# A change to a kernel

A Trainium2 kernel in raw Bass. Each change is traced through the code before it is run; then its result is given, and at the end why.

## The inputs

The reference program's inputs, by name, type and shape:

~~~text
x: float32 [16, 256, 256]
ctx_768: float32 [16, 120, 192]
mask_BxS_bf1: bool [16, 256]
mask_BxS2_bf1: bool [16, 120]
L0_xattn_Wq: float32 [256, 512]
L0_xattn_Wk: float32 [192, 512]
L0_xattn_Wv: float32 [192, 512]
L0_xattn_Wo: float32 [512, 256]
L0_xattn_bo: float32 [256]
L0_ffn_weight: float32 [256, 256]
L0_ffn_bias: float32 [256]
L1_xattn_w_q: float32 [256, 256]
L1_xattn_b_q: float32 [256]
L1_xattn_w_k: float32 [192, 256]
L1_xattn_b_k: float32 [256]
L1_xattn_w_v: float32 [192, 256]
L1_xattn_b_v: float32 [256]
L1_xattn_w_o: float32 [256, 256]
L1_xattn_b_o: float32 [256]
L1_ffn_gate_w: float32 [16, 256]
L1_ffn_expert_w: float32 [16, 256, 256]
L1_ffn_expert_b: float32 [16, 256]
L2_xattn_Wq: float32 [256, 1024]
L2_xattn_Wk: float32 [192, 1024]
L2_xattn_Wv: float32 [192, 1024]
L2_xattn_Wout: float32 [1024, 256]
L2_xattn_bout: float32 [256]
L2_ffn_ternary_weight: int32 [256, 256]
L2_ffn_bias: float32 [256]
L2_ffn_act_scale: float32 []
L3_xattn_Wq: float32 [256, 128]
L3_xattn_Wk: float32 [192, 128]
L3_xattn_Wv: float32 [192, 256]
L3_xattn_W_film_in: float32 [256, 512]
L3_xattn_b_film_in: float32 [512]
L3_xattn_W_film_out: float32 [256, 512]
L3_xattn_b_film_out: float32 [512]
L3_xattn_g_norm_in: float32 [256]
L3_xattn_b_norm_in: float32 [256]
L3_xattn_g_norm_out: float32 [256]
L3_xattn_b_norm_out: float32 [256]
L3_xattn_g_ffn: float32 [256]
L3_xattn_b_ffn: float32 [256]
L3_xattn_W1: float32 [256, 1024]
L3_xattn_b1: float32 [1024]
L3_xattn_W2: float32 [1024, 256]
L3_xattn_b2: float32 [256]
L3_xattn_log_dt: float32 [256]
L3_xattn_A_re: float32 [256, 64]
L3_xattn_A_im: float32 [256, 64]
L3_xattn_C_re: float32 [256, 64]
L3_xattn_C_im: float32 [256, 64]
L3_xattn_D_skip: float32 [256]
L3_xattn_mod_gate: float32 []
L3_ffn_Wr: float32 [8, 256]
L3_ffn_Wqkv: float32 [8, 256, 384]
L3_ffn_Wo: float32 [8, 128, 256]
~~~

## The kernel

This version passes the check below. Parts that the changes do not touch are left out, as marked.

~~~python
from contextlib import ExitStack
import numpy as np
import concourse.bass as bass
from concourse import mybir
F32 = mybir.dt.float32
BF16 = mybir.dt.bfloat16
F32R = mybir.dt.float32r
I32 = mybir.dt.int32
U32 = mybir.dt.uint32
U8 = mybir.dt.uint8
ALU = mybir.AluOpType
ACT = mybir.ActivationFunctionType
AX = mybir.AxisListType
P = 128
B, S, D = 16, 256, 256
NCTX, DC = 120, 192
LANES = S // P
TILES = B * LANES
DK = D // P
CP = DC // 2
# ... lines 21 to 24 left out
        self.sem, self.base = sem, 0
    def count(self, n):
        return self.base + n + 1
class Chain:
    def __init__(self, eng, sem):
        self.eng, self.sem, self.n = eng, sem, 0
    def restart(self):
        if self.n:
            self.eng.sem_clear(self.sem)
        self.n = 0
    def restart_always(self):
        self.eng.sem_clear(self.sem)
        self.n = 0
    def link(self, instruction):
        self.n += 1
        instruction.then_inc(self.sem, 1)
        self.eng.wait_ge(self.sem, self.n)
# ... lines 42 to 49 left out
class Whole:
    def __init__(self, nc, io, ctx):
        self.nc, self.io = nc, io
        self.x_res = ctx.enter_context(nc.sbuf_tensor("x_res", [P, TILES + 1, D], F32))
        self.ident = ctx.enter_context(nc.sbuf_tensor("ident", [P, P], F32))
        self.ident16 = ctx.enter_context(nc.sbuf_tensor("ident16", [P, P], BF16))
        self.ones = ctx.enter_context(nc.sbuf_tensor("ones", [P, P], F32))
# ... lines 57 to 59 left out
        self.mean_var = ctx.enter_context(nc.sbuf_tensor("mean_var", [P, LANES, 2], F32))
        self.rstd = ctx.enter_context(nc.sbuf_tensor("rstd", [P, LANES], F32))
        self.psum = ctx.enter_context(nc.psum_tensor("psum", [P, 8, 512], F32))
# ... lines 63 to 69 left out
    def lane(self, s):
        return self.psum[:, 4 * s:4 * s + 4, :]
    def advance(self, **events):
        for name, n in events.items():
            self.counters[name].base += n
LOOKED_BACK = ("x_updated", "kv_ready", "exped", "attn_ready", "gated_used", "prob_t_psum", "prob_t_ready",
               "prob_t_ready2", "film_out_ready", "xn_kept", "xn_t_psum", "gather_psum", "gather_kept", "rope_kept")
def load_x(nc, w):
    loaded = w.counter("inputs_loaded")
    for name in LOOKED_BACK:
        w.counter(name).base = 1
    with nc.Block() as block:
        @block.sync
        def _(sp):
# ... lines 84 to 90 left out
            sp.dma_start(w.ident[:, :], w.io["ident"]).then_inc(loaded.sem, 16)
            sp.wait_ge(loaded.sem, 16 * 5)
        @block.vector
        def _(dve):
            dve.memset(w.ones[:, :], 1.0)
            dve.memset(w.x_res[:, TILES, :], 0.0)
# ... lines 97 to 99 left out
            dve.tensor_copy(w.ident16[:, :], w.ident[:, :])
    loaded.base += 16 * 5
def store_x(nc, w, out):
    stored = w.counter("output_stored")
    with nc.Block() as block:
        @block.sync
        def _(sp):
            out_tiles = out.rearrange("b (l p) d -> p (b l) d", p=P)
            step = TILES // 4
            for c in range(4):
                sp.dma_start(out_tiles[:, c * step:(c + 1) * step, :],
                             w.x_res[:, c * step:(c + 1) * step, :]).then_inc(stored.sem, 16)
            sp.wait_ge(stored.sem, 16 * 4)
def layernorm_stats(dve, w, chain, u, s):
    chain.link(dve.bn_stats(w.stats[:, s, :], w.x_res[:, u, :]))
    dve.bn_aggr(w.mean_var[:, s, :], w.stats[:, s, :]).then_inc(w.counter("stats_ready").sem, 1)
def layernorm_rstd(pool, w, chain, u, s):
    pool.wait_ge(w.counter("stats_ready").sem, w.counter("stats_ready").count(u))
    chain.link(pool.tensor_tensor(w.rstd[:, s:s + 1], w.mean_var[:, s, 1:2], w.eps[:, 0:1], ALU.add))
    pool.tensor_tensor(w.rstd[:, s:s + 1], w.rstd[:, s:s + 1], w.neg_half[:, 0:1],
                       ALU.pow).then_inc(w.counter("rstd_ready").sem, 1)
def layernorm_apply(dve, w, xn, u, s):
    dve.wait_ge(w.counter("rstd_ready").sem, w.counter("rstd_ready").count(u))
    return dve.tensor_scalar(xn, w.x_res[:, u, :], w.mean_var[:, s, 0:1], w.rstd[:, s:s + 1],
                             ALU.subtract, ALU.mult)
def transpose_tile(pe, w, xn, bank, ident):
    for k in range(DK):
        last = pe.transpose(bank[:, k * P:(k + 1) * P], xn[:, k * P:(k + 1) * P], ident)
    return last
def attention_stage(tag, heads, dim, q_w, k_w, v_w, o_w, o_b, q_b=None, k_b=None, v_b=None):
    pad = max(dim, 32)
    inner = heads * pad
    parts = inner // P
    per = P // pad
    scale = float(dim) ** -0.5
    def stage(nc, w, ctx):
        io = w.io
        def sb(name, shape, dt=F32):
            return ctx.enter_context(nc.sbuf_tensor(f"{tag}_{name}", shape, dt))
        wq = sb("wq", [P, DK, inner])
# ... lines 140 to 161 stand in the diff
        loaded = w.counter("weights_loaded")
        loads = []
        if padded:
            for k in range(DK):
                loads.append((wq[:, k, :].rearrange("p (h e) -> p h e", e=pad)[:, :, 0:dim],
                              io[q_w][k * P:(k + 1) * P, :].rearrange("p (h e) -> p h e", e=dim)))
            for k in range(2):
                for dst, src in ((wk, io[k_w]), (wv, io[v_w])):
                    loads.append((dst[:, k, :].rearrange("p (h e) -> p h e", e=pad)[:, :, 0:dim],
                                  src[k * CP:(k + 1) * CP, :].rearrange("p (h e) -> p h e", e=dim)))
            for r in range(per):
                loads.append((wo[r * pad:r * pad + dim, :, :],
                              io[o_w].rearrange("(k r e) n -> r e k n", r=per, e=dim)[r]))
        else:
            loads.append((wq[:, :, :], io[q_w].rearrange("(k p) n -> p k n", p=P)))
            loads.append((wk[:, :, :], io[k_w].rearrange("(k p) n -> p k n", p=CP)))
            loads.append((wv[:, :, :], io[v_w].rearrange("(k p) n -> p k n", p=CP)))
            loads.append((wo[:, :, :], io[o_w].rearrange("(k p) n -> p k n", p=P)))
        if biased:
            for r in range(per):
# ... lines 182 to 203 stand in the diff
                if padded:
                    sp.wait_ge(cleared.sem, cleared.count(0))
                for dst, src in loads:
                    sp.dma_start(dst, src).then_inc(loaded.sem, 16)
                sp.wait_ge(loaded.sem, all_loaded)
            @block.gpsimd
            def _(pool):
                chain = Chain(pool, w.chains["pool"])
                if padded:
                    for t in (wq, wk, wv, wo):
                        pool.memset(t[:, :, :], 0.0)
                    for t in (bq, bk):
# ... lines 216 to 378 stand in the diff
    def stage(nc, w, ctx):
        io = w.io
        def sb(name, shape, dt=F32):
            return ctx.enter_context(nc.sbuf_tensor(f"{tag}_{name}", shape, dt))
        w_t = sb("w_t", [P, DK, D], BF16)
        w_scale = sb("w_scale", [P, D])
        bias = sb("bias", [P, D])
        prepare(nc, w, sb, w_t, w_scale, bias)
        xn = sb("xn", [P, LANES, D])
        x_scale = sb("x_scale", [P, LANES])
        x_inv = sb("x_inv", [P, LANES])
        x_q = sb("x_q", [P, LANES, D], BF16)
        x_qt = sb("x_qt", [P, LANES, DK, P], BF16)
        x_bias = sb("x_bias", [P, LANES, D])
        scaled = sb("scaled", [P, LANES, D])
        sig = w.counter
        xn_ready, xn_t_psum, xn_t_ready = sig("xn_ready"), sig("xn_t_psum"), sig("xn_t_ready")
        out_psum, x_updated, x_biased = sig("out_psum"), sig("x_updated"), sig("x_biased")
        with nc.Block() as block:
            @block.gpsimd
            def _(pool):
                chain = Chain(pool, w.chains["pool"])
                with pool.Fori(0, B) as i:
                    for s in range(LANES):
                        layernorm_rstd(pool, w, chain, i * LANES + s, s)
                    chain.restart()
                    for s in range(LANES):
                        u = i * LANES + s
                        pool.wait_ge(x_updated.sem, x_updated.count(i * LANES - 1))
                        pool.tensor_tensor(x_bias[:, s, :], w.x_res[:, u, :], bias[:, :],
                                           ALU.add).then_inc(x_biased.sem, 1)
            @block.vector
            def _(dve):
                chain = Chain(dve, w.chains["dve"])
                with dve.Fori(0, B) as i:
                    for s in range(LANES):
                        layernorm_stats(dve, w, chain, i * LANES + s, s)
                    for s in range(LANES):
                        u = i * LANES + s
                        chain.link(layernorm_apply(dve, w, xn[:, s, :], u, s))
                        if per_token:
                            chain.link(dve.tensor_reduce(x_scale[:, s:s + 1], xn[:, s, :], AX.X, ALU.max,
# ... lines 421 to 423 left out
                            chain.link(dve.reciprocal(x_inv[:, s:s + 1], x_scale[:, s:s + 1]))
# ... lines 425 to 432 left out
                        dve.tensor_scalar(x_q[:, s, :], xn[:, s, :], 127.0, None,
                                          ALU.min).then_inc(xn_ready.sem, 1)
                    for s in range(LANES):
                        u = i * LANES + s
                        dve.wait_ge(out_psum.sem, out_psum.count(u))
# ... lines 438 to 447 left out
                        dve.engine_nop().then_inc(x_updated.sem, 1)
                    chain.restart()
            @block.scalar
            def _(act):
                with act.Fori(0, B) as i:
                    for s in range(LANES):
                        u = i * LANES + s
                        act.wait_ge(xn_t_psum.sem, xn_t_psum.count(u))
                        act.activation(x_qt[:, s, :, :],
                                       w.lane(s)[:, 0, 0:P].bitcast(BF16).rearrange("p (k t) -> p k t", t=P),
                                       ACT.Copy).then_inc(xn_t_ready.sem, 1)
            @block.tensor
            def _(pe):
                with pe.Fori(0, B) as i:
                    for s in range(LANES):
                        pe.wait_ge(xn_ready.sem, xn_ready.count(i * LANES + s))
                        transpose_tile(pe, w, x_q[:, s, :], w.lane(s)[:, 0, 0:P].bitcast(BF16),
                                       w.ident16[:, :]).then_inc(xn_t_psum.sem, 1)
                    for s in range(LANES):
                        u = i * LANES + s
                        pe.wait_ge(xn_t_ready.sem, xn_t_ready.count(u))
# ... lines 469 to 471 left out
                        last.then_inc(out_psum.sem, 1)
# ... lines 473 to 476 left out
def prepare_int8(nc, w, sb, w_t, w_scale, bias):
# ... lines 478 to 484 left out
    with nc.Block() as block:
        @block.sync
        def _(sp):
            sp.dma_start(weight[:, :, :], w.io["L0_ffn_weight"].rearrange("(m p) n -> p m n", p=P)
                         ).then_inc(loaded.sem, 16)
            sp.dma_start(bias[:, :], w.io["L0_ffn_bias"].partition_broadcast(P)).then_inc(loaded.sem, 16)
            sp.wait_ge(loaded.sem, all_loaded)
        @block.vector
        def _(dve):
# ... lines 494 to 506 left out
            dve.engine_nop().then_inc(quantised.sem, 1)
# ... lines 508 to 524 left out
    loaded.base = all_loaded
    w.advance(w_quantised=1, w_turned=1)
def prepare_ternary(nc, w, sb, w_t, w_scale, bias):
# ... lines 528 to 530 left out
    with nc.Block() as block:
        @block.sync
        def _(sp):
            sp.dma_start(weight[:, :, :], w.io["ternary_t"].rearrange("(k p) n -> p k n", p=P)
                         ).then_inc(loaded.sem, 16)
            sp.dma_start(bias[:, :], w.io["L2_ffn_bias"].partition_broadcast(P)).then_inc(loaded.sem, 16)
            sp.dma_start(w_scale[:, 0:1], w.io["act_scale"].partition_broadcast(P)).then_inc(loaded.sem, 16)
# ... lines 538 to 546 left out
    loaded.base = all_loaded
EXPERTS = 16
PAIRS = EXPERTS // 2
def experts_stage(nc, w, ctx):
    io = w.io
    def sb(name, shape, dt=F32):
        return ctx.enter_context(nc.sbuf_tensor(f"moe_{name}", shape, dt))
# ... lines 554 to 560 left out
    ones_r = sb("ones_r", [2, P], F32R)
    is_low = sb("is_low", [2, 1])
    iota = sb("iota", [P, EXPERTS])
    xn = sb("xn", [P, LANES, D])
    xn_t = sb("xn_t", [P, LANES, DK, P])
    xn_high = sb("xn_high", [P, LANES, DK, P], F32R)
    xn_low = sb("xn_low", [P, LANES, DK, P], F32R)
    top = sb("top", [P, LANES])
    e = sb("e", [P, LANES, EXPERTS])
    total = sb("total", [P, LANES])
# ... lines 571 to 579 left out
    sig = w.counter
# ... lines 581 to 585 left out
    xn_ready, xn_t_psum, xn_t_ready = sig("xn_ready"), sig("xn_t_psum"), sig("xn_t_ready")
    parts_ready = sig("xn_parts_ready")
    gate_psum, shifted, exped = sig("scores_psum"), sig("shifted"), sig("exped")
# ... lines 589 to 591 left out
    with nc.Block() as block:
        @block.sync
        def _(sp):
            sp.dma_start(gate[:, :, :], io["gate_t"].rearrange("(k p) e -> p k e", p=P)).then_inc(loaded.sem, 16)
            sp.dma_start(iota[:, :], io["iota"][0:EXPERTS].partition_broadcast(P)).then_inc(loaded.sem, 16)
# ... lines 597 to 605 left out
        def _(pool):
            chain = Chain(pool, w.chains["pool"])
            def prepare(u, s):
                layernorm_rstd(pool, w, chain, u, s)
                pool.wait_ge(xn_t_ready.sem, xn_t_ready.count(u))
                pool.tensor_tensor(xn_low[:, s, :, :], xn_t[:, s, :, :], xn_high[:, s, :, :].bitcast(F32),
                                   ALU.subtract).then_inc(parts_ready.sem, 1)
# ... lines 613 to 619 left out
        def _(dve):
            chain = Chain(dve, w.chains["dve"])
            dve.wait_ge(loaded.sem, few_loaded)
            def shift(u, s):
# ... lines 624 to 626 left out
                dve.tensor_scalar(e[:, s, :], logits, top[:, s:s + 1], None, ALU.subtract
                                  ).then_inc(shifted.sem, 1)
            def pick_two(u, s):
                dve.wait_ge(exped.sem, exped.count(u))
# ... lines 631 to 656 left out
            layernorm_apply(dve, w, xn[:, 0, :], 0, 0).then_inc(xn_ready.sem, 1)
# ... lines 658 to 665 left out
            with dve.Fori(0, B) as i:
                chain.restart_always()
                for s in range(LANES):
                    u = i * LANES + s
                    for p in range(PAIRS):
# ... lines 671 to 673 left out
                        if p == NORM_AT:
                            layernorm_apply(dve, w, xn[:, 1 - s, :], u + 1, 1 - s).then_inc(xn_ready.sem, 1)
# ... lines 676 to 719 left out
        def _(pe):
            def normalised(u, s):
# ... lines 722 to 755 left out
    loaded.base = few_loaded
# ... lines 757 to 759 left out
    w.advance(expert_psum=TILES * PAIRS, gated_ready=TILES * PAIRS, gated_used=TILES * PAIRS,
              we_high_ready=CUTS, we_low_ready=CUTS, expert_bias_ready=1)
def global_attention_stage(nc, w, ctx):
    heads, dim = 8, 128
    inner = heads * dim
# ... lines 765 to 767 left out
    TURN = 4
    NORM_AT, TURN_AT, QUERY_AT = 2, 3, 5
    io = w.io
    def sb(name, shape, dt=F32):
        return ctx.enter_context(nc.sbuf_tensor(f"global_{name}", shape, dt))
    KEYS = B * NCTX
    KT = KEYS // P
    k_t = sb("k_t", [P, heads, KEYS])
    v = sb("v", [P, KT, inner])
    sig = w.counter
    loaded, projected, copied = sig("weights_loaded"), sig("kv_ready"), sig("kv_copied")
    with ExitStack() as once, nc.Block() as block:
        wk = once.enter_context(nc.sbuf_tensor("global_wk", [CP, 2, inner], F32))
        wv = once.enter_context(nc.sbuf_tensor("global_wv", [CP, 2, inner], F32))
        ctx_t = once.enter_context(nc.sbuf_tensor("global_ctx_t", [CP, 2, KEYS], F32))
# ... lines 783 to 821 left out
    loaded.base = all_loaded
    w.advance(kv_ready=len(groups), kv_copied=(len(groups) + 1) // 2, kv_copied2=len(groups) // 2)
    wq = sb("wq", [P, DK, inner])
    wo = sb("wo", [P, heads, D])
    xn = sb("xn", [P, D])
    xn_t = sb("xn_t", [P, DK, P])
    q_t = sb("q_t", [P, heads, P])
    top = sb("top", [P, chunks])
    bias = sb("bias", [P, 2])
    part_sum = sb("part_sum", [P, heads, chunks])
    inverse = sb("inverse", [P, 2])
    prob = sb("prob", [P, 2, KEYS])
    prob_t = sb("prob_t", [P, 2, TURN, P])
    attn_t = sb("attn_t", [P, 2, P])
    all_loaded = loaded.base + 32
    turns = [list(range(t * TURN, min((t + 1) * TURN, KT))) for t in range(chunks)]
    xn_ready, xn_t_psum, xn_t_ready = sig("xn_ready"), sig("xn_t_psum"), sig("xn_t_ready")
    q_psum, q_ready = sig("q_psum"), sig("q_ready")
    scores_psum, bias_ready, exped = sig("scores_psum"), sig("shifted"), sig("exped")
    prob_t_psum, even_ready, odd_ready = sig("prob_t_psum"), sig("prob_t_ready"), sig("prob_t_ready2")
    attn_psum, attn_ready = sig("attn_psum"), sig("attn_ready")
    out_psum, x_updated = sig("out_psum"), sig("x_updated")
    with nc.Block() as block:
# ... lines 845 to 857 left out
        def _(dve):
            chain = Chain(dve, w.chains["dve"])
            dve.wait_ge(loaded.sem, all_loaded)
            def maximum(n, h):
                for c in range(chunks):
                    dve.wait_ge(scores_psum.sem, scores_psum.count(n * chunks + c))
                    ins = dve.tensor_reduce(top[:, c:c + 1], w.psum[:, c, 0:chunk], AX.X, ALU.max)
# ... lines 865 to 868 left out
            def turn(n, t):
                dve.wait_ge(prob_t_psum.sem, prob_t_psum.count(n * chunks + t))
                size = len(turns[t])
                dve.tensor_copy(prob_t[:, t % 2, 0:size, :],
                                w.psum[:, 4 + t % 2, 0:size * P].rearrange("p (k t) -> p k t", t=P)
                                ).then_inc((odd_ready if t % 2 else even_ready).sem, 1)
# ... lines 875 to 915 left out
        def _(act):
            act.wait_ge(loaded.sem, all_loaded)
            def exponential(n, h):
                act.wait_ge(bias_ready.sem, bias_ready.count(n))
                for c in range(chunks):
                    act.activation(prob[:, h % 2, c * chunk:(c + 1) * chunk], w.psum[:, c, 0:chunk], ACT.Exp,
                                   bias=bias[:, h % 2:h % 2 + 1], scale=scale,
                                   accum_out=part_sum[:, h % heads, c:c + 1]).then_inc(exped.sem, 1)
            def normalised(u):
# ... lines 925 to 941 left out
        def _(pe):
            pe.wait_ge(loaded.sem, all_loaded)
            def scores(n, h, first=False):
# ... lines 945 to 949 left out
            def turn(n, h, t):
                if t == 0:
                    pe.wait_ge(exped.sem, exped.count(n * chunks + chunks - 1))
                ready = odd_ready if t % 2 else even_ready
                pe.wait_ge(ready.sem, ready.count(n * 2 + t // 2 - 1))
                for j, kt in enumerate(turns[t]):
                    last = pe.transpose(w.psum[:, 4 + t % 2, j * P:(j + 1) * P],
                                        prob[:, h % 2, kt * P:(kt + 1) * P], w.ident[:, :])
                last.then_inc(prob_t_psum.sem, 1)
# ... lines 959 to 974 left out
            def normalised(u):
# ... lines 976 to 1019 left out
    loaded.base = all_loaded
    n_heads = TILES * heads
    w.advance(**{name: TILES + 1 for name in ("stats_ready", "rstd_ready", "xn_ready", "xn_t_psum", "xn_t_ready")})
    w.advance(q_psum=2 * TILES + 2, q_ready=2 * TILES + 2, shifted=n_heads + 1)
    w.advance(scores_psum=(n_heads + 1) * chunks, exped=(n_heads + 1) * chunks)
    w.advance(**{name: n_heads for name in ("attn_psum", "attn_ready", "out_psum", "x_updated")})
    w.advance(prob_t_psum=n_heads * chunks, prob_t_ready=n_heads * 2, prob_t_ready2=n_heads * 2)
# ... lines 1027 to 1039 left out
FREQ = 2 * S
GROUP = P // SEQ_A
TWO_PI = 6.283185
def spectral_kernel(nc, w, ctx):
    io = w.io
    def keep(name, shape):
        return ctx.enter_context(nc.sbuf_tensor(f"ssm_{name}", shape, F32))
    by_cos, by_sin, by_last = (keep(n, [P, DK, D]) for n in ("by_cos", "by_sin", "by_last"))
    sig = w.counter
# ... lines 1049 to 1052 left out
    with ExitStack() as once, nc.Block() as block:
        def sb(name, shape):
            return once.enter_context(nc.sbuf_tensor(f"ssm_{name}", shape, F32))
# ... lines 1056 to 1059 left out
        r, turn, tan, cos, sin, half = (sb(n, [P, D]) for n in ("r", "turn", "tan", "cos", "sin", "half"))
# ... lines 1061 to 1082 left out
        def _(act):
# ... lines 1084 to 1091 left out
            for n, t in enumerate((sin, cos, half)):
                ins = act.activation(t[:, :], angle[:, n, :], ACT.Sin, scale=TWO_PI)
# ... lines 1094 to 1188 left out
    loaded.base = all_loaded
    gathered.base += 16 * GROUP
    w.advance(ssm_dve=4, ssm_act=7, states_made=1, lag_psum=1, lag_copied=1, spectra_psum=1)
    return by_cos, by_sin, by_last
def selective_stage(nc, w, ctx):
    heads, dim, top_k = 4, 32, 32
# ... lines 1195 to 1197 left out
    io = w.io
    by_cos, by_sin, by_last = spectral_kernel(nc, w, ctx)
    def sb(name, shape, dt=F32):
        return ctx.enter_context(nc.sbuf_tensor(f"sel_{name}", shape, dt))
    wq = sb("wq", [P, DK, heads * dim])
    wk = sb("wk", [CP, 2, heads * dim])
    wv = sb("wv", [CP, 2, D])
# ... lines 1205 to 1208 left out
    is_low = sb("is_low", [2, 1])
    ones_r = sb("ones_r", [2, P], F32R)
    rows = {n: sb(n, [P, D]) for n in ("g_norm_in", "b_norm_in", "g_ffn", "b_ffn", "g_norm_out", "b_norm_out",
# ... lines 1212 to 1222 left out
    ctx_t = sb("ctx_t", [CP, 2, B, NCTX])
    ctx_b = sb("ctx_b", [CP, 2, NCTX])
    k_t = sb("k_t", [P, NCTX])
    v = sb("v", [NCTX, D])
    xl_t = sb("xl_t", [P, DK, LANES, P])
    q_t = sb("q_t", [P, LANES, P])
    score = sb("score", [P, heads, LANES, NCTX])
    rest = sb("rest", [P, heads, LANES, NCTX])
    top = sb("top", [P, heads, LANES])
    best = sb("best", [P, heads, LANES, 8])
    total = sb("total", [P, heads, LANES])
# ... lines 1234 to 1250 left out
    sig = w.counter
    loaded = sig("weights_loaded")
    film_b_ready, spec_ready = sig("film_b_ready"), sig("spec_ready")
    loads = [(wq[:, :, :], io["L3_xattn_Wq"].rearrange("(k p) n -> p k n", p=P)),
# ... lines 1255 to 1307 left out
    with nc.allow_non_contiguous_dma(reason="biases by partition"), nc.Block() as block:
# ... lines 1309 to 1320 left out
                    pool.tensor_copy(ctx_b[:, :, :], ctx_t[:, :, i, :]).then_inc(c_["ctx_copied"].sem, 1)
# ... lines 1322 to 1345 left out
        def _(dve):
# ... lines 1347 to 1359 left out
            def stats(half, i, which, x):
                st, mean_var, _ = norms[half]
                for s in range(LANES):
                    ins = dve.bn_stats(st[:, s, :], x(s))
# ... lines 1364 to 1386 left out
                    dve.tensor_copy(v[:, :], w.psum[0:NCTX, 0, P:P + D]).then_inc(c_["kv_copied"].sem, 1)
# ... lines 1388 to 1390 left out
                        "p (l t) -> p l t", t=P)).then_inc(c_["q_ready"].sem, 1)
# ... lines 1392 to 1414 left out
                    dve.engine_nop().then_inc(c_["shifted"].sem, 1)
# ... lines 1416 to 1475 left out
                    dve.tensor_tensor(tiles, tiles, y[:, :, :], ALU.add).then_inc(c_["x_updated"].sem, 1)
# ... lines 1477 to 1491 left out
                                   scale=scale).then_inc(c_["exped"].sem, 1)
# ... lines 1493 to 1534 left out
                    last.then_inc(c_["kv_ready"].sem, 1)
# ... lines 1536 to 1547 left out
                    last.then_inc(c_["q_psum"].sem, 1)
# ... lines 1549 to 1556 left out
                    last.then_inc(c_["scores_psum"].sem, 1)
# ... lines 1558 to 1621 left out
    loaded.base = all_loaded
    w.advance(**{name: B for name in once})
    w.advance(film_b_ready=1, spec_ready=2 * B, film_out_ready=B, hid_psum=4 * B, hid_ready=4 * B, stats_a=2 * B, rstd_a=2 * B, stats_b=2 * B,
              rstd_b=2 * B)
def chosen_attention_stage(nc, w, ctx):
# ... lines 1627 to 1629 left out
    GROUPS = 2
    io = w.io
    N = B * slots
    def sb(name, shape, dt=F32):
        return ctx.enter_context(nc.sbuf_tensor(f"cho_{name}", shape, dt))
# ... lines 1635 to 1639 left out
    wo = sb("wo", [P, experts, D])
# ... lines 1641 to 1650 left out
    xn = sb("xn", [P, LANES, D])
    xn_t = sb("xn_t", [P, LANES, DK, P])
# ... lines 1653 to 1656 left out
    sig = w.counter
    loaded = sig("weights_loaded")
    loads = [(wr[:, :, :], io["wr_t"].rearrange("(k p) e -> p k e", p=P))]
# ... lines 1660 to 1666 left out
    xn_ready, xn_t_psum, xn_t_ready = sig("xn_ready"), sig("xn_t_psum"), sig("xn_t_ready")
    gate_psum, exped = sig("scores_psum"), sig("exped")
# ... lines 1669 to 1758 left out
    loaded.base = all_loaded
    w.advance(choice_step=3, choice_turned=3)
# ... lines 1761 to 1805 left out
    w.advance(xn_kept=B, hot_ready=TILES, gather_psum=B, gather_kept=2 * B, rope_kept=2 * B)
# ... lines 1807 to 1852 left out
    w.advance(qkv_psum=experts, half_swapped=2 * experts, qkv_kept=experts, v_kept=experts)
    q_b = sb("q_b", [P, experts, slots])
    v_b = sb("v_b", [P, experts, slots])
    masked = sb("masked", [P, GROUPS, P])
    top = sb("top", [P, GROUPS])
    total = sb("total", [P, GROUPS])
    prob_t = sb("prob_t", [P, GROUPS, P])
# ... lines 1860 to 1863 left out
    staged, scores_psum, shifted = sig("staged"), sig("scores_psum"), sig("shifted")
    prob_t_psum, prob_t_ready = sig("prob_t_psum"), sig("prob_t_ready")
    attn_psum, attn_ready, put_psum, put_ready = (sig(n) for n in ("attn_psum", "attn_ready", "put_psum",
                                                                  "put_ready"))
    hot_t_psum, hot_t_ready, out_psum, x_updated = (sig(n) for n in ("hot_t_psum", "hot_t_ready", "out_psum",
                                                                    "x_updated"))
    inverse_ready = sig("inverse_ready")
# ... lines 1871 to 1973 left out
    w.advance(staged=B)
# ... lines 1975 to 1990 left out
    turn = 2.0 * np.pi / FREQ
# ... lines 1992 to 1995 left out
    last = np.cos(np.pi * t)
# ... lines 1997 to 2049 left out
    arrays, io = {}, {}
    for name, a in lay_out(inputs).items():
        arrays[f"in_{name}"] = a
        io[name] = nc.dram_tensor(f"in_{name}", a.shape, mybir.dt.from_np(a.dtype), kind="ExternalInput").ap()
# ... lines 2054 to 2057 left out
~~~

## The check

Each version is built for the chip and then run in the instruction-level simulator with its race detector on. The run must end, and the outputs must be finite and agree with the reference within bounds. A version can fail by a data race, a semaphore race, a deadlock, NaN or inf, wrong values, a read of memory that it has not written, or a refusal by the build. The simulator fills memory that was never written with NaN and refuses most reads of bytes that still belong to an earlier tile.

## Change 1, to the kernel above

~~~diff
--- before.py
+++ after.py
@@ -140,22 +140,28 @@
         wk = sb("wk", [CP, 2, inner])
         wv = sb("wv", [CP, 2, inner])
         wo = sb("wo", [P, parts, D])
-        bo = sb("bo", [1, D])
+        bo = sb("bo", [2, D])
+        bo_high = sb("bo_high", [2, D], F32R)
+        bo_parts = sb("bo_parts", [2, D], F32R)
+        bv_high = sb("bv_high", [2, inner], F32R)
+        bv_parts = sb("bv_parts", [2, inner], F32R)
+        is_low = sb("is_low", [2, 1])
+        ones_r = sb("ones_r", [2, P], F32R)
         ctx_t = sb("ctx_t", [CP, 2, B, NCTX])
         ctx_b = sb("ctx_b", [CP, 2, NCTX])
         bq = sb("bq", [P, parts])
         bk = sb("bk", [P, parts])
-        bv = sb("bv", [1, inner])
+        bv = sb("bv", [2, inner])
         k_t = sb("k_t", [P, parts, NCTX])
         v = sb("v", [NCTX, inner])
         xn = sb("xn", [P, LANES, D])
-        xn_t = sb("xn_t", [P, LANES, DK, P])
-        q_t = sb("q_t", [P, LANES, parts, P])
-        top = sb("top", [P, LANES, per, parts])
-        total = sb("total", [P, LANES, per, parts])
+        xn_t = sb("xn_t", [P, DK, P])
+        q_t = sb("q_t", [P, parts, P])
+        top = sb("top", [P, per, parts])
+        total = sb("total", [P, per, parts])
         prob = sb("prob", [P, LANES, per, parts, NCTX])
-        prob_t = sb("prob_t", [NCTX, LANES, per, parts, P])
-        attn_t = sb("attn_t", [P, LANES, parts, P])
+        prob_t = sb("prob_t", [NCTX, per, parts, P])
+        attn_t = sb("attn_t", [P, parts, P])
         padded = pad != dim
         biased = q_b is not None
         cleared = w.counter("weights_cleared")
@@ -182,22 +188,33 @@
                 for dst, src in ((bq, io[q_b]), (bk, io[k_b])):
                     loads.append((dst[r * pad:r * pad + dim, :],
                                   src.rearrange("(k r e) -> r e k", r=per, e=dim)[r]))
-            loads.append((bv[:, :].rearrange("p (h e) -> p h e", e=pad)[:, :, 0:dim],
-                          io[v_b].rearrange("(a h e) -> a h e", a=1, e=dim)))
-        loads.append((bo[:, :], io[o_b].rearrange("(a n) -> a n", a=1)))
+            for row in range(2):
+                loads.append((bv[row:row + 1, :].rearrange("p (h e) -> p h e", e=pad)[:, :, 0:dim],
+                              io[v_b].rearrange("(a h e) -> a h e", a=1, e=dim)))
+        loads.append((bo[:, :], io[o_b].partition_broadcast(2)))
         loads.append((ctx_t[:, :, :, :], io["ctx_t"].rearrange("(k p) b j -> p k b j", p=CP)))
         all_loaded = loaded.base + 16 * len(loads)
         sig = w.counter
-        ctx_copied, kv_ready, kv_copied = sig("ctx_copied"), sig("kv_ready"), sig("kv_copied")
+        ctx_copied, k_psum, k_ready, v_psum, v_ready = (
+            sig(n) for n in ("ctx_copied", "k_psum", "k_ready", "v_psum", "v_ready"))
         xn_ready, xn_t_psum, xn_t_ready = sig("xn_ready"), sig("xn_t_psum"), sig("xn_t_ready")
         q_psum, q_ready = sig("q_psum"), sig("q_ready")
         scores_psum, shifted, exped = sig("scores_psum"), sig("shifted"), sig("exped")
-        inverse_ready, normalised = sig("inverse_ready"), sig("normalised")
+        normalised, rows_split = sig("normalised"), sig("rows_split")
         prob_t_psum, prob_t_ready = sig("prob_t_psum"), sig("prob_t_ready")
         attn_psum, attn_ready = sig("attn_psum"), sig("attn_ready")
         out_psum, x_updated = sig("out_psum"), sig("x_updated")
-        def blocks_of(bank_view):
-            return bank_view[:, 0:per, 0:parts * NCTX].rearrange("p r (k j) -> p r k j", j=NCTX)
+        scores = w.psum[:, 0:per, 0:parts * NCTX].rearrange("p r (k j) -> p r k j", j=NCTX)
+        def turns(eng, turn):
+            def some(t):
+                return lambda ahead: 0 <= t + ahead < TILES
+            for t in range(-3, 0):
+                turn(t, t % LANES, t // LANES, some(t))
+            with eng.Fori(0, B - 2) as i:
+                for s in range(LANES):
+                    turn(i * LANES + s, s, i, lambda ahead: True)
+            for t in range(TILES - 4, TILES):
+                turn(t, t % LANES, t // LANES, some(t))
         with nc.allow_non_contiguous_dma(reason="padded weights"), nc.Block() as block:
             @block.sync
             def _(sp):
@@ -216,163 +233,176 @@
                         pool.memset(t[:, :], 0.0)
                     pool.memset(bv[:, :], 0.0).then_inc(cleared.sem, 1)
                 pool.wait_ge(loaded.sem, all_loaded)
-                with pool.Fori(0, B) as i:
-                    pool.wait_ge(kv_ready.sem, kv_ready.count(i - 1))
-                    pool.tensor_copy(ctx_b[:, :, :], ctx_t[:, :, i, :]).then_inc(ctx_copied.sem, 1)
-                    for s in range(LANES):
-                        layernorm_rstd(pool, w, chain, i * LANES + s, s)
-                    chain.restart()
-                    for s in range(LANES):
-                        u = i * LANES + s
-                        pool.wait_ge(inverse_ready.sem, inverse_ready.count(u))
-                        pool.tensor_tensor(
-                            prob[:, s, :, :, :], prob[:, s, :, :, :],
-                            total[:, s, :, :].unsqueeze(3).to_broadcast([P, per, parts, NCTX]),
-                            ALU.mult).then_inc(normalised.sem, 1)
+                def turn(t, s, batch, exists):
+                    if s == 0:
+                        chain.restart_always()
+                    if exists(3):
+                        layernorm_rstd(pool, w, chain, t + 3, 1 - s)
+                    if s == 0 and exists(2):
+                        if exists(0):
+                            pool.wait_ge(v_psum.sem, v_psum.count(batch))
+                        pool.tensor_copy(ctx_b[:, :, :], ctx_t[:, :, batch + 1, :]).then_inc(ctx_copied.sem, 1)
+                turns(pool, turn)
+                chain.restart_always()
             @block.vector
             def _(dve):
                 chain = Chain(dve, w.chains["dve"])
                 dve.wait_ge(loaded.sem, all_loaded)
-                with dve.Fori(0, B) as i:
-                    for s in range(LANES):
-                        layernorm_stats(dve, w, chain, i * LANES + s, s)
-                    for s in range(LANES):
-                        u = i * LANES + s
-                        layernorm_apply(dve, w, xn[:, s, :], u, s).then_inc(xn_ready.sem, 1)
-                    dve.wait_ge(kv_ready.sem, kv_ready.count(i))
-                    dve.tensor_copy(v[:, :], w.lane(1)[0:NCTX, 3, 0:inner]).then_inc(kv_copied.sem, 1)
-                    for s in range(LANES):
-                        u = i * LANES + s
-                        dve.wait_ge(q_psum.sem, q_psum.count(u))
-                        src = w.lane(s)[:, 1, 0:parts * P].rearrange("p (k t) -> p k t", t=P)
+                dve.tensor_scalar(is_low[:, :], w.ident[0:2, 1:2], -1.0, None, ALU.mult)
+                chain.link(dve.tensor_copy(ones_r[:, :], w.ones[0:2, :]))
+                for raw, high, both in ((bo, bo_high, bo_parts),) + (((bv, bv_high, bv_parts),) if biased else ()):
+                    chain.link(dve.tensor_copy(high[:, :], raw[:, :]))
+                    chain.link(dve.scalar_tensor_tensor(both[:, :], high[:, :].bitcast(F32), is_low[:, :],
+                                                        raw[:, :], ALU.mult, ALU.add))
+                dve.engine_nop().then_inc(rows_split.sem, 1)
+                def turn(t, s, batch, exists):
+                    if s == 0:
+                        chain.restart_always()
+                    p = 1 - s
+                    all_keys = [P, per, parts, NCTX]
+                    if exists(1):
+                        dve.wait_ge(scores_psum.sem, scores_psum.count(t + 1))
+                        chain.link(dve.tensor_reduce(top[:, :, :], scores, AX.X, ALU.max))
+                        dve.tensor_tensor(prob[:, p, :, :, :], scores,
+                                          top[:, :, :].unsqueeze(3).to_broadcast(all_keys),
+                                          ALU.subtract).then_inc(shifted.sem, 1)
+                    if exists(3):
+                        layernorm_stats(dve, w, chain, t + 3, p)
+                    if exists(1):
+                        dve.wait_ge(exped.sem, exped.count(t + 1))
+                        chain.link(dve.tensor_reduce(total[:, :, :], prob[:, p, :, :, :], AX.X, ALU.add))
+                        chain.link(dve.reciprocal(total[:, :, :], total[:, :, :]))
+                        dve.tensor_tensor(prob[:, p, :, :, :], prob[:, p, :, :, :],
+                                          total[:, :, :].unsqueeze(3).to_broadcast(all_keys),
+                                          ALU.mult).then_inc(normalised.sem, 1)
+                    if exists(3):
+                        layernorm_apply(dve, w, xn[:, p, :], t + 3, p).then_inc(xn_ready.sem, 1)
+                    if exists(2):
+                        dve.wait_ge(q_psum.sem, q_psum.count(t + 2))
+                        src = w.psum[:, 1, 0:parts * P].rearrange("p (k t) -> p k t", t=P)
                         if biased:
-                            dve.tensor_tensor(q_t[:, s, :, :], src,
-                                              bq[:, :].unsqueeze(2).to_broadcast([P, parts, P]),
-                                              ALU.add).then_inc(q_ready.sem, 1)
+                            ins = dve.tensor_tensor(q_t[:, :, :], src,
+                                                    bq[:, :].unsqueeze(2).to_broadcast([P, parts, P]), ALU.add)
                         else:
-                            dve.tensor_copy(q_t[:, s, :, :], src).then_inc(q_ready.sem, 1)
-                    for s in range(LANES):
-                        u = i * LANES + s
-                        dve.wait_ge(scores_psum.sem, scores_psum.count(u))
-                        scores = blocks_of(w.lane(s))
-                        chain.link(dve.tensor_reduce(top[:, s, :, :], scores, AX.X, ALU.max))
-                        dve.tensor_tensor(
-                            prob[:, s, :, :, :], scores,
-                            top[:, s, :, :].unsqueeze(3).to_broadcast([P, per, parts, NCTX]),
-                            ALU.subtract).then_inc(shifted.sem, 1)
-                    for s in range(LANES):
-                        u = i * LANES + s
-                        dve.wait_ge(exped.sem, exped.count(u))
-                        chain.link(dve.tensor_reduce(total[:, s, :, :], prob[:, s, :, :, :], AX.X, ALU.add))
-                        dve.reciprocal(total[:, s, :, :], total[:, s, :, :]).then_inc(inverse_ready.sem, 1)
-                    for s in range(LANES):
-                        u = i * LANES + s
-                        dve.wait_ge(prob_t_psum.sem, prob_t_psum.count(u))
-                        dve.tensor_copy(prob_t[:, s, :, :, :],
-                                        w.lane(s)[0:NCTX, 0:per, 0:parts * P]
-                                        .rearrange("p r (k t) -> p r k t", t=P)).then_inc(prob_t_ready.sem, 1)
-                    for s in range(LANES):
-                        u = i * LANES + s
-                        dve.wait_ge(out_psum.sem, out_psum.count(u))
-                        dve.tensor_tensor(w.x_res[:, u, :], w.lane(s)[:, 1, 0:D], w.x_res[:, u, :],
+                            ins = dve.tensor_copy(q_t[:, :, :], src)
+                        ins.then_inc(q_ready.sem, 1)
+                    if exists(0):
+                        dve.wait_ge(out_psum.sem, out_psum.count(t))
+                        dve.tensor_tensor(w.x_res[:, t, :], w.psum[:, 0, 0:D], w.x_res[:, t, :],
                                           ALU.add).then_inc(x_updated.sem, 1)
-                    chain.restart()
+                turns(dve, turn)
+                chain.restart_always()
             @block.scalar
             def _(act):
                 act.wait_ge(loaded.sem, all_loaded)
-                with act.Fori(0, B) as i:
-                    act.wait_ge(kv_ready.sem, kv_ready.count(i))
-                    k_psum = w.lane(0)[:, 3, 0:parts * NCTX].rearrange("p (k j) -> p k j", j=NCTX)
-                    for k in range(parts):
-                        last = act.activation(k_t[:, k, :], k_psum[:, k, :], ACT.Identity,
-                                              bias=bk[:, k:k + 1] if biased else 0.0)
-                    last.then_inc(kv_copied.sem, 1)
-                    for s in range(LANES):
-                        u = i * LANES + s
-                        act.wait_ge(xn_t_psum.sem, xn_t_psum.count(u))
-                        act.activation(xn_t[:, s, :, :],
-                                       w.lane(s)[:, 0, 0:D].rearrange("p (k t) -> p k t", t=P),
+                def turn(t, s, batch, exists):
+                    if exists(0):
+                        act.wait_ge(prob_t_psum.sem, prob_t_psum.count(t))
+                        act.activation(prob_t[:, :, :, :], w.psum[0:NCTX, 4:4 + per, 0:parts * P]
+                                       .rearrange("p r (k t) -> p r k t", t=P),
+                                       ACT.Copy).then_inc(prob_t_ready.sem, 1)
+                        act.wait_ge(attn_psum.sem, attn_psum.count(t))
+                        act.activation(attn_t[:, :, :],
+                                       w.psum[:, 4, 0:parts * P].rearrange("p (k t) -> p k t", t=P),
+                                       ACT.Copy).then_inc(attn_ready.sem, 1)
+                    if exists(2):
+                        act.wait_ge(xn_t_psum.sem, xn_t_psum.count(t + 2))
+                        act.activation(xn_t[:, :, :], w.psum[:, 0, 0:D].rearrange("p (k t) -> p k t", t=P),
                                        ACT.Copy).then_inc(xn_t_ready.sem, 1)
-                    for s in range(LANES):
-                        u = i * LANES + s
-                        act.wait_ge(shifted.sem, shifted.count(u))
-                        act.activation(prob[:, s, :, :, :], prob[:, s, :, :, :], ACT.Exp,
+                    if exists(1):
+                        act.wait_ge(shifted.sem, shifted.count(t + 1))
+                        act.activation(prob[:, 1 - s, :, :, :], prob[:, 1 - s, :, :, :], ACT.Exp,
                                        scale=scale).then_inc(exped.sem, 1)
-                    for s in range(LANES):
-                        u = i * LANES + s
-                        act.wait_ge(attn_psum.sem, attn_psum.count(u))
-                        act.activation(attn_t[:, s, :, :],
-                                       w.lane(s)[:, 0, 0:parts * P].rearrange("p (k t) -> p k t", t=P),
-                                       ACT.Copy).then_inc(attn_ready.sem, 1)
+                    if s == 0 and exists(2):
+                        act.wait_ge(k_psum.sem, k_psum.count(batch + 1))
+                        for k in range(parts):
+                            last = act.activation(k_t[:, k, :], w.psum[:, 3, k * NCTX:(k + 1) * NCTX],
+                                                  ACT.Identity, bias=bk[:, k:k + 1] if biased else 0.0)
+                        last.then_inc(k_ready.sem, 1)
+                    if s == 1 and exists(1):
+                        act.wait_ge(v_psum.sem, v_psum.count(batch + 1))
+                        act.activation(v[:, :], w.psum[0:NCTX, 2, 0:inner], ACT.Copy).then_inc(v_ready.sem, 1)
+                turns(act, turn)
             @block.tensor
             def _(pe):
                 pe.wait_ge(loaded.sem, all_loaded)
-                with pe.Fori(0, B) as i:
-                    pe.wait_ge(ctx_copied.sem, ctx_copied.count(i))
-                    pe.wait_ge(x_updated.sem, x_updated.count(i * LANES - 1))
-                    for m in range(parts):
-                        for k in range(2):
-                            pe.matmul(w.lane(0)[:, 3, m * NCTX:(m + 1) * NCTX], wk[:, k, m * P:(m + 1) * P],
-                                      ctx_b[:, k, :], start=(k == 0), stop=(k == 1))
-                    for k in range(2):
-                        last = pe.matmul(w.lane(1)[0:NCTX, 3, 0:inner], ctx_b[:, k, :], wv[:, k, :],
-                                         start=(k == 0), stop=(k == 1 and not biased))
-                    if biased:
-                        last = pe.matmul(w.lane(1)[0:NCTX, 3, 0:inner], w.ones[0:1, 0:NCTX], bv[:, :],
-                                         start=False, stop=True)
-                    last.then_inc(kv_ready.sem, 1)
-                    for s in range(LANES):
-                        pe.wait_ge(xn_ready.sem, xn_ready.count(i * LANES + s))
-                        transpose_tile(pe, w, xn[:, s, :], w.lane(s)[:, 0, :],
-                                       w.ident[:, :]).then_inc(xn_t_psum.sem, 1)
-                    for s in range(LANES):
-                        pe.wait_ge(xn_t_ready.sem, xn_t_ready.count(i * LANES + s))
-                        for m in range(parts):
-                            for k in range(DK):
-                                last = pe.matmul(w.lane(s)[:, 1, m * P:(m + 1) * P],
-                                                 wq[:, k, m * P:(m + 1) * P], xn_t[:, s, k, :],
-                                                 start=(k == 0), stop=(k == DK - 1))
-                        last.then_inc(q_psum.sem, 1)
-                    pe.wait_ge(kv_copied.sem, kv_copied.base + 2 * i + 2)
-                    for s in range(LANES):
-                        pe.wait_ge(q_ready.sem, q_ready.count(i * LANES + s))
+                pe.wait_ge(rows_split.sem, rows_split.count(0))
+                def turn(t, s, batch, exists):
+                    if exists(0):
+                        pe.wait_ge(normalised.sem, normalised.count(t))
+                        for r in range(per):
+                            for k in range(parts):
+                                last = pe.transpose(w.psum[0:NCTX, 4 + r, k * P:(k + 1) * P],
+                                                    prob[:, s, r, k, :], w.ident[:, :])
+                        last.then_inc(prob_t_psum.sem, 1)
+                    if exists(-1):
+                        pe.wait_ge(x_updated.sem, x_updated.count(t - 1))
+                    if exists(1):
+                        if s == 1:
+                            pe.wait_ge(k_ready.sem, k_ready.count(batch + 1))
+                        else:
+                            pe.wait_ge(v_ready.sem, v_ready.count(batch))
+                        pe.wait_ge(q_ready.sem, q_ready.count(t + 1))
                         for r in range(per):
                             for k in range(parts):
                                 rows = slice(r * pad, (r + 1) * pad)
-                                last = pe.matmul(w.lane(s)[:, r, k * NCTX:(k + 1) * NCTX],
-                                                 q_t[rows, s, k, :], k_t[rows, k, :], start=True, stop=True)
+                                last = pe.matmul(w.psum[:, r, k * NCTX:(k + 1) * NCTX],
+                                                 q_t[rows, k, :], k_t[rows, k, :], start=True, stop=True)
                         last.then_inc(scores_psum.sem, 1)
-                    for s in range(LANES):
-                        pe.wait_ge(normalised.sem, normalised.count(i * LANES + s))
-                        for r in range(per):
-                            for k in range(parts):
-                                last = pe.transpose(w.lane(s)[0:NCTX, r, k * P:(k + 1) * P],
-                                                    prob[:, s, r, k, :], w.ident[:, :])
-                        last.then_inc(prob_t_psum.sem, 1)
-                    for s in range(LANES):
-                        pe.wait_ge(prob_t_ready.sem, prob_t_ready.count(i * LANES + s))
+                    if exists(0):
+                        pe.wait_ge(prob_t_ready.sem, prob_t_ready.count(t))
                         for k in range(parts):
                             for r in range(per):
                                 h = k * per + r
-                                last = pe.matmul(w.lane(s)[r * pad:(r + 1) * pad, 0, k * P:(k + 1) * P],
-                                                 v[:, h * pad:(h + 1) * pad], prob_t[:, s, r, k, :],
+                                last = pe.matmul(w.psum[r * pad:(r + 1) * pad, 4, k * P:(k + 1) * P],
+                                                 v[:, h * pad:(h + 1) * pad], prob_t[:, r, k, :],
                                                  start=True, stop=True)
                         last.then_inc(attn_psum.sem, 1)
-                    for s in range(LANES):
-                        pe.wait_ge(attn_ready.sem, attn_ready.count(i * LANES + s))
+                    if exists(1):
+                        pe.wait_ge(shifted.sem, shifted.count(t + 1))
+                    if exists(2):
+                        pe.wait_ge(xn_ready.sem, xn_ready.count(t + 2))
+                        transpose_tile(pe, w, xn[:, s, :], w.psum[:, 0, :], w.ident[:, :]).then_inc(xn_t_psum.sem, 1)
+                    if s == 0 and exists(2):
+                        pe.wait_ge(ctx_copied.sem, ctx_copied.count(batch + 1))
+                        for m in range(parts):
+                            for k in range(2):
+                                last = pe.matmul(w.psum[:, 3, m * NCTX:(m + 1) * NCTX],
+                                                 wk[:, k, m * P:(m + 1) * P], ctx_b[:, k, :],
+                                                 start=(k == 0), stop=(k == 1))
+                        last.then_inc(k_psum.sem, 1)
+                    if s == 1 and exists(1):
+                        if biased:
+                            pe.matmul(w.psum[0:NCTX, 2, 0:inner], ones_r[:, 0:NCTX], bv_parts[:, :], start=True,
+                                      stop=False)
+                        for k in range(2):
+                            last = pe.matmul(w.psum[0:NCTX, 2, 0:inner], ctx_b[:, k, :], wv[:, k, :],
+                                             start=(k == 0 and not biased), stop=(k == 1))
+                        last.then_inc(v_psum.sem, 1)
+                    if exists(2):
+                        pe.wait_ge(xn_t_ready.sem, xn_t_ready.count(t + 2))
+                        for m in range(parts):
+                            for k in range(DK):
+                                last = pe.matmul(w.psum[:, 1, m * P:(m + 1) * P],
+                                                 wq[:, k, m * P:(m + 1) * P], xn_t[:, k, :],
+                                                 start=(k == 0), stop=(k == DK - 1))
+                        last.then_inc(q_psum.sem, 1)
+                    if exists(0):
+                        pe.wait_ge(attn_ready.sem, attn_ready.count(t))
+                        pe.matmul(w.psum[:, 0, 0:D], ones_r[:, :], bo_parts[:, :], start=True, stop=False)
                         for k in range(parts):
-                            pe.matmul(w.lane(s)[:, 1, 0:D], attn_t[:, s, k, :], wo[:, k, :],
-                                      start=(k == 0), stop=False)
-                        pe.matmul(w.lane(s)[:, 1, 0:D], w.ones[0:1, :], bo[:, :], start=False,
-                                  stop=True).then_inc(out_psum.sem, 1)
+                            last = pe.matmul(w.psum[:, 0, 0:D], attn_t[:, k, :], wo[:, k, :],
+                                             start=False, stop=(k == parts - 1))
+                        last.then_inc(out_psum.sem, 1)
+                turns(pe, turn)
         loaded.base = all_loaded
         if padded:
             cleared.base += 1
-        w.advance(ctx_copied=B, kv_ready=B, kv_copied=2 * B)
-        w.advance(**{name: TILES for name in (
+        w.advance(**{name: B for name in ("ctx_copied", "k_psum", "k_ready", "v_psum", "v_ready")})
+        w.advance(rows_split=1, **{name: TILES for name in (
             "stats_ready", "rstd_ready", "xn_ready", "xn_t_psum", "xn_t_ready", "q_psum", "q_ready",
-            "scores_psum", "shifted", "exped", "inverse_ready", "normalised", "prob_t_psum",
-            "prob_t_ready", "attn_psum", "attn_ready", "out_psum", "x_updated")})
+            "scores_psum", "shifted", "exped", "normalised", "prob_t_psum", "prob_t_ready",
+            "attn_psum", "attn_ready", "out_psum", "x_updated")})
     return stage
 def quantised_stage(tag, prepare):
     per_token = tag == "int8"
~~~

### Trace

1. The diff by hunk.
 - Allocation: `bo` and `bv` gain a second row; `bo_high`, `bo_parts`, `bv_high`, `bv_parts`, `is_low`, `ones_r` are new; `xn_t`, `q_t`, `top`, `total`, `prob_t`, `attn_t` lose the lane dimension.
 - Loads and names: `bv` by two row DMAs, `bo` by `partition_broadcast(2)`; counters `k_psum`, `k_ready`, `v_psum`, `v_ready`, `rows_split`; `turns` drives t = -3 to 31.
 - Pool: rstd for t+3, and `ctx_b`.
 - Vector: row splitting, softmax t+1, norm t+3, query t+2, residual t.
 - Scalar: `prob_t`, `attn_t`, `xn_t`, exp, `k_t`, `v`.
 - Tensor: the same stages over banks 0 to 7.
 - Advances changed to match.

2. Trip counts. TILES = 32. Prologue t = -3, -2, -1 gives s = 1, 0, 1 and batch = -2, -1, -1. The loop runs i = 0..13, so t = 0..27; the tail is 28..31. In the loop t+3 is at most 30, so a constant True is right. Stats exist for t = -3..28 (32), q for -2..29 (32), scores and exp for -1..30 (32), output for 0..31 (32). K runs at s=0, t = -2..28: 16. V runs at s=1, t = -1..29: 16. `ctx_copied` is 16. Every advance agrees.

3. Are the bias rows right? `is_low` is `ident[0:2, 1:2]` times -1, so row 0 is 0 and row 1 is -1. `high * is_low + raw` gives the rounded raw value in row 0 and raw - high in row 1. `ones_r` has two rows of ones, so K = 2 sums high and low to the bias. Both rows of `bo` are loaded; `bv` is cleared over both rows when padded, and each row is loaded. `is_low` is not linked, but the `ones_r` link and the `high` link both stand between it and its reader, and Vector is a strict FIFO by the Trainium skill's "TensorE: Matmul & The Clock Gate". `rows_split` follows those waits, and Tensor waits for it. The matmul operands are both F32R and were written under that type.

4. Does an accumulation group break? V opens with the bias at start=True, then both k add; without bias k=0 starts. Output opens with `bo_parts`, then every `attn_t` matmul has start=False. Nothing else writes bank 2 or bank 0 inside those groups, so the bank-wide clear that the Trainium skill's "PSUM — Partial Sum Buffer" describes hits no open group. K, scores and q groups close one before another opens.

5. Bank 0 carries scores(t+1), the transpose of t+2 and output t. At t=0 Tensor waits `x_updated.count(-1)`, which is the base, and `x_updated` is a LOOKED_BACK name. Scores(1) are written; `shifted.count(1)` is incremented by the subtract that reads them last, and Tensor waits for it before transposing tile 2. It waits `xn_t_ready.count(2)` before output 0. At t=1 it waits `x_updated.count(0)` before scores(2). At t=-1, scores(0) follow turn -2's wait on `xn_t_ready.count(0)`. At t=30 no transpose exists, yet `shifted.count(31)` is still waited for before output 30; at t=31 `x_updated.count(30)` suffices.

6. Can scores hit K or V when `per` is 4? K lands in bank 3 at even t; the next scores are at odd t and wait `k_ready.count(batch + 1)`. V lands in bank 2 at odd t; the next even turn waits `v_ready.count(batch)`. At t=-1, K(0) from t=-2 is awaited; at t=0, V(0) from t=-1. Both writes in turn follow `shifted.count(t + 1)` where scores exist. q in bank 1 follows that wait too, and the next scores wait `q_ready`. Among the scores, row tile r writes its own bank r, so no two of their row tiles share a bank.

7. Banks 4 and up: transposes of prob(t), then `prob_t_ready.count(t)`, then attention into bank 4, then `attn_ready.count(t)` before output. The next turn's transposes follow it. With `per` = 4 the highest bank is 7. No open read remains.

8. Single buffers. `xn_t(t+2)` is written after `xn_t_psum(t+2)`, later in the Tensor stream than q(t+1). `q_t(t+2)` follows `q_psum(t+2)`, after scores(t+1). `prob_t(t)` follows the transposes, after attention(t-1). `attn_t(t)` follows attention(t), after output(t-1). The same skill page on the Tensor engine states that matmuls complete in program order, so each increment covers the earlier readers.

9. `k_t` for batch b+1 is written after K(b+1), itself after scores(2b+1), the last user of batch b. `v` for b+1 is written after V(b+1), which follows attention(2b+1). `ctx_b` for b+1 waits `v_psum.count(b)`, the last reader of the old contents; t=-2 needs no wait, being the first copy.

10. Two-slot buffers. `xn[p]` for t+3 overwrites tile t+1, transposed in turn t-1; Vector has already waited `scores_psum.count(t + 1)` from turn t. At t=-1, `scores_psum.count(0)` follows tile 0's transpose. `prob[p]` for t+1 replaces t-1 under the same wait. Exp waits `shifted`, the sum waits `exped`, and the transpose waits `normalised`. `rstd[p]` for t+3 waits `stats_ready`, raised by `bn_aggr` queued after the apply of t+1. `mean_var` is safe likewise: that apply waited for Pool's rstd, and the linked `bn_stats` of t+3 stands between the apply and the `bn_aggr`.

11. Vector and Pool chains. Top to subtract, total to reciprocal, and reciprocal to multiply are linked. At t=-3, s=1, no clear occurs; n simply continues from the five or fewer set-up links. Every s=0 turn clears after all links were waited for, including the loop body's first turn, so the unrolled n matches every trip. Both chains clear at the end. Each new counter has one incrementing engine.

12. Is there a cycle in turn t? Tensor needs `q_ready(t+1)` and `xn_ready(t+2)`, both from Vector's turn t-1. Vector issues shifted and stats(t+3) before waiting on exp. Pool's rstd(t+3) needs only those stats; then, at even t, Pool waits `v_psum.count(batch)` and refills `ctx_b`. Scalar's prob_t and attention copies need only Tensor work that precedes them; exp(t+1) sits behind `xn_t(t+2)`, which needs shifted(t+1), already issued. Then `normalised`, q and output follow. Turn -2 needs `xn_ready(0)` from turn -3. No edge turns back.

13. Space and legality. Taking inner = 512, new rows cost about 6.5 KiB, while halving `prob_t` and the others gives back more. Pool touches only SBUF. Each Vector instruction has at most one PSUM tensor input. Scalar's multi-bank PSUM read for `prob_t` is at most 3 free dimensions in fp32.

14. Forecast: all counts, lifetimes and waits close. The riskiest access is the shared bank 0, where the transpose of t+2 follows scores t+1; `pe.wait_ge(shifted.sem, shifted.count(t + 1))` closes it. The remaining doubt is builder treatment of mixed F32R and fp32 groups. A pass is expected.

Verdict before the run: it passes the check (chance of passing: 88 in 100).

### Result

The version passed the check.

## Why change 1 passed

A near version failed with a data race:

~~~text
PsumBankConflict: PSUM bank conflict (core 0): PE WRITE(psum) and the earlier DVE READ(psum) both use PSUM bank 0, partitions 0-31, and nothing orders them: the earlier instruction is DVE instruction #329 and engine PE is only synchronized with DVE instructions through #328.
Prior Instruction I-330 : DVE TensorTensor wait:S[out_psum]>=31 out=[dt.float32@x_res_set+7680:[[8448, 128], [1, 256]]] in=[dt.float32@psum_set:[[4096, 128], [1, 256]], dt.float32@x_res_set+7680:[[8448, 128], [1, 256]]] op=AluOpType.add  update:S[x_updated]++1
[cut]
~~~

From that version to this one:

~~~diff
--- before.py
+++ after.py
@@ -336,4 +336,6 @@
                                                     prob[:, s, r, k, :], w.ident[:, :])
                         last.then_inc(prob_t_psum.sem, 1)
+                    if exists(-1):
+                        pe.wait_ge(x_updated.sem, x_updated.count(t - 1))
                     if exists(1):
                         if s == 1:
@@ -341,6 +343,4 @@
                         else:
                             pe.wait_ge(v_ready.sem, v_ready.count(batch))
-                        if exists(-1):
-                            pe.wait_ge(x_updated.sem, x_updated.count(t - 1))
                         pe.wait_ge(q_ready.sem, q_ready.count(t + 1))
                         for r in range(per):
~~~

The tight place is bank 0, which in turn t holds scores(t+1), the transpose of tile t+2 and output(t). Vector reads output(t-1) there, so Tensor must see `x_updated.count(t - 1)` before writing the bank again. Here that wait stands under `if exists(-1):`. At t = 31 this is true, although `exists(1)` and `exists(2)` are false, so output(31) waits for the residual add of tile 30.

In the near version the wait was nested inside `if exists(1):`. Up to t = 30 it still ran. At t = 31 it vanished with the scores, and no remaining Tensor wait covered that add. The message shows this: the earlier DVE add waits `S[out_psum]>=31` and writes at `x_res_set+7680`, which is 30 × 256, tile 30; the PE is synchronized only through #328 and the add is #329. The PE instruction is cut, but likely it is the `bo_parts` matmul opening output(31).

The rule is the checker's, in the message: two engines on one bank and one 32-partition quadrant need an order. The Trainium skill's page "PSUM — Partial Sum Buffer" agrees, calling such an overlap a hardware collision. Within a turn, `shifted.count(t + 1)` and `xn_t_ready.count(t + 2)` order the bank's other uses. No chip run is shown.

The trace in hindsight. The forecast was right. Step 5 decided it: it walked bank 0 through the ends and found "at t=31 `x_updated.count(30)` suffices", which is exactly the wait the near version lost. Step 14 instead named the `shifted` wait as the closer of the riskiest access; that is a choice of emphasis, and the near run shows the `x_updated` wait is just as necessary. Step 13 rested on an assumed inner of 512, because the stage's call is left out; its 6.5 KiB is right for that value. The pass settles step 14's doubt about the builder and the mixed F32R and fp32 groups, for this checker only.

To carry over. When a software pipeline guards each piece of work with an existence test, check in the last turns that a wait protecting a shared PSUM bank is guarded by the previous reader's existence, not by that of work which has already run out.
